# A change to a kernel

A Trainium2 kernel in raw Bass. Each change is traced through the code before it is run; then its result is given, and at the end why.

## The inputs

From the reference program:

~~~python
kernel_name = 'mk_perceiver_d1_seqx_r2_b5b8dc'
~~~

The reference program's inputs, by name, type and shape:

~~~text
x: float32 [2, 128, 2048]
ctx_4096: float32 [2, 2048, 2048]
L0_xattn_x1_scale: float32 [1]
L0_xattn_x1_zp: float32 [1]
L0_xattn_x2_scale: float32 [1]
L0_xattn_x2_zp: float32 [1]
L0_attn_Wq: float32 [2048, 2048]
L0_attn_Wkv: float32 [2048, 128]
L0_attn_Wo: float32 [2048, 2048]
L0_ffn_qweight: int32 [256, 2048]
L0_ffn_qzeros: int32 [16, 256]
L0_ffn_scales: float32 [16, 2048]
L0_ffn_bias: float32 [2048]
~~~

## The kernel

This version passes the check below. Parts that the changes do not touch are left out, as marked.

~~~python
import numpy as np
import concourse.bass as bass
from concourse import mybir
from contextlib import ExitStack
F32 = mybir.dt.float32
F32R = mybir.dt.float32r
BF16 = mybir.dt.bfloat16
U8 = mybir.dt.uint8
U16 = mybir.dt.uint16
I32 = mybir.dt.int32
ALU = mybir.AluOpType
ACT = mybir.ActivationFunctionType
AXX = mybir.AxisListType.X
P = 128
B = 2
D = 2048
KT = D // P
CH = 512
NCH = D // CH
HEADS = 32
DH = D // HEADS
GRP = 4
PAIRS = KT // GRP
UNITS = B * GRP
EPS = 1e-5
QSHIFT = 128.0
MASKED = -3.0e38
RAW = 2
SPLIT = 4
Q8 = 4
AHEAD = SPLIT
BITS = 4
GROUPSIZE = 128
QROWS = D * BITS // 32
HALVES = QROWS // P
PACK = 32 // BITS
PER_GROUP = GROUPSIZE // PACK
CTX_TILES = B * KT
GROUPS = D // GROUPSIZE
NPAIR = KT // 2
CBLK = 32
W_KV, W_Q, W_O, W_F, W_END = 0, 1, 1 + KT, 1 + 2 * KT, 1 + 3 * KT
POOL_UPPER = (W_O + 2, W_O + 3)
POOL_LOWER = (W_KV, W_O + 2, W_O + 3, W_F, W_F + 1, W_F + 2)
def slopes():
    start = 2.0 ** (-2.0 ** (-(np.log2(HEADS) - 3)))
    return [float(np.float32(start ** (i + 1))) for i in range(HEADS)]
def gemm_order(first, last):
    runs = [range(first)] + [[k] for k in range(first, KT - last)] + [range(KT - last, KT)]
    return [(k, b) for run in runs for b in range(B) for k in run]
def perceiver(nc, x, ctx_in, s1, z1, s2, z2, wq, wkv, wo, qweight, qzeros, scales, bias, out):
# ... lines 52 to 55 left out
    with ExitStack() as ec:
        def sb(name, shape, dt):
            return ec.enter_context(nc.sbuf_tensor(name, shape, dt))
        def sem(name):
            return ec.enter_context(nc.semaphore(name))
        resid = sb("resid", [P, B, D], F32)
        work = sb("work", [P, B, D], F32)
        xt_hi = sb("xt_hi", [P, KT, B * P], F32R)
        xt_lo = sb("xt_lo", [P, KT, B * P], F32R)
        raw = sb("raw", [P, RAW, D], F32)
        w_hi = sb("w_hi", [P, SPLIT, D], F32R)
        with nc.sbuf_tensor("ctx_raw", [P, Q8, D], F32) as ctx_raw:
            pass
        w_lo = sb("w_lo", [P, SPLIT, D], F32R)
        arena = sb("arena", [P, 3 * D], F32)
        alibi = sb("alibi", [P, GRP, 2, PAIRS, P], F32)
        with nc.sbuf_tensor("qt", [P, B, KT, P], F32) as qt:
            pass
        corr = sb("corr", [P, D], F32)
        corr_r = sb("corr_r", [P, D], F32R)
        kv_t = sb("kv_t", [P, B * P], F32)
        k_t = sb("k_t", [P, B * P], F32)
        v_rows = sb("v_rows", [P, B, DH], F32)
# ... lines 79 to 103 left out
        group_of = sb("group_of", [P, HALVES, P], F32R)
        rsum = sb("rsum", [P, B * P], F32R)
        part_lo = sb("part_lo", [P, 2], F32)
        one_row = sb("one_row", [P, 1], F32)
        q8 = arena[:, 0:D].bitcast(U8).rearrange("p (s n) -> p s n", s=4)
        q16 = arena[:, D:2 * D].bitcast(BF16).rearrange("p (s n) -> p s n", s=2)
        at = arena[:, 2 * D:3 * D].bitcast(BF16).rearrange("p (k m) -> p k m", k=KT)
        prob = arena[:, 0:D].rearrange("p (s n) -> p s n", s=2)
        prob_t = arena[:, D:2 * D].rearrange("p (s n) -> p s n", s=2)
        packed = arena[:, 0:2 * D].bitcast(I32).rearrange("p (h n) -> p h n", h=HALVES)
        scale_hi = arena[:, 2 * D:3 * D].bitcast(BF16).rearrange("p (h n) -> p h n", h=HALVES)
        a8 = qt[:, 0].rearrange("p k m -> p (k m)").bitcast(U8)
        a16 = qt[:, 1].rearrange("p k m -> p (k m)").bitcast(BF16).rearrange("p (b n) -> p b n", b=B)
        sel = qt[:, 0, KT // 2:KT // 2 + NCH, :]
        corr_z = qt[:, 1].rearrange("p k m -> p (k m)")
        zraw = kv_t[:].bitcast(I32)
        rsum_t = k_t[:].bitcast(F32R)
        rtmp = kv_t[:]
        scale = alibi[:].rearrange("p g a t k -> p (g a t k)").rearrange("p (h n) -> p h n", h=HALVES)
        alibi_flat = alibi[:].rearrange("p g a t k -> p g a (t k)")
        bank = ec.enter_context(nc.psum_tensor("bank", [P, 8, CH], F32))
        x_loaded = [sem(f"x_loaded{b}") for b in range(B)]
        prm_loaded = sem("prm_loaded")
        wkv_loaded = sem("wkv_loaded")
        ctx_loaded = [sem(f"ctx_loaded{s}") for s in range(Q8)]
        raw_loaded = [sem(f"raw_loaded{s}") for s in range(RAW)]
        packed_loaded = sem("packed_loaded")
        scales_loaded = sem("scales_loaded")
        corr_loaded = sem("corr_loaded")
        bias_loaded = sem("bias_loaded")
        k_dup = sem("k_dup")
        stored = sem("stored")
        idents_set = sem("idents_set")
        eps_set = sem("eps_set")
        pool_step = sem("pool_step")
        alibi_set = sem("alibi_set")
        dve_step = sem("dve_step")
        prm_set = sem("prm_set")
# ... lines 142 to 152 left out
        ctx_mm = sem("ctx_mm")
# ... lines 154 to 167 left out
        gemm_done = sem("gemm_done")
        kv_out = sem("kv_out")
        vt_done = sem("vt_done")
        v_out = sem("v_out")
        q_out = sem("q_out")
        qt_done = sem("qt_done")
        qt_out = sem("qt_out")
        score_done = sem("score_done")
        score_out = sem("score_out")
        mx_set = sem("mx_set")
        exp_done = sem("exp_done")
        prob_set = sem("prob_set")
        pt_done = sem("pt_done")
# ... lines 181 to 198 left out
        def raw_slot(w):
            return w % RAW
        def raw_arrivals(w):
            return 16 * ((w - W_Q) // RAW + 1)
        COLSUM_BANK = (4, 3)
        AT_BANK = 6
        def tr_bank(n, g):
            return g % 3 if n == 0 else 4 * (n % B) + g
        def nibble_slot(m):
            return work[:, 1, :] if m == 0 else raw[:, m % RAW, :]
        def nibble_values(m, e):
            return nibble_slot(m).bitcast(BF16).rearrange("p (n e) -> p n e", e=2)[:, :, e]
        def product_done(engine, stage, b):
            if b == 0:
                engine.wait_ge(gemm_done, stage + 1)
            else:
                engine.wait_ge(w_used, W_Q + KT * (stage + 1))
        def lower_part(engine, w):
            if w in POOL_LOWER:
                engine.wait_ge(pool_lo, POOL_LOWER.index(w) + 1)
            else:
                engine.wait_ge(split_lo, w + 1 - sum(v < w for v in POOL_LOWER))
        def upper_part(engine, w):
            engine.wait_ge(split_hi, w + 1 - sum(v < w for v in POOL_UPPER))
        @block.sync
        def _(sp):
            for i, p in enumerate((s1, z1, s2, z2)):
                sp.dma_start(prm[:, i:i + 1], p.unsqueeze(0).to_broadcast([P, 1])).then_inc(prm_loaded, 16)
            for s in range(Q8):
                sp.dma_start(ctx_raw[:, s, :], ctx_tiles[s]).then_inc(ctx_loaded[s], 16)
            sp.dma_start(resid[:, 1, :], x[1]).then_inc(x_loaded[1], 16)
            def ctx_groups(first, end):
                with sp.Fori(first, end) as g:
                    for s in range(Q8):
                        sp.wait_ge(ctx_q, g * Q8 + (s - Q8 + 1))
                        sp.dma_start(ctx_raw[:, s, :], ctx_tiles[g * Q8 + s]).then_inc(ctx_loaded[s], 16)
            ctx_groups(1, KT // Q8)
            sp.wait_ge(a8_set, 2)
            sp.dma_start(work[:, 1, :].rearrange("p (t n) -> p t n", t=KT), wkv_tile).then_inc(wkv_loaded, 16)
            ctx_groups(KT // Q8, CTX_TILES // Q8)
            for k in range(RAW):
                sp.dma_start(raw[:, raw_slot(W_Q + k), :], wq_tiles[k]).then_inc(raw_loaded[raw_slot(W_Q + k)], 16)
            def load_weight(tiles, base, k):
                lower_part(sp, base + k - RAW)
                s = raw_slot(base + k)
                sp.dma_start(raw[:, s, :], tiles[k]).then_inc(raw_loaded[s], 16)
            def weight_pairs(tiles, base, first, end):
                with sp.Fori(0, (end - first) // RAW) as g:
                    for i in range(RAW):
                        s = raw_slot(base + first + i)
                        sp.wait_ge(split_lo, g * RAW + (base + first + i - RAW))
                        sp.dma_start(raw[:, s, :], tiles[g * RAW + (first + i)]).then_inc(raw_loaded[s], 16)
            weight_pairs(wq_tiles, W_Q, 2, KT)
            sp.wait_ge(kv_out, 1)
            sp.dma_start(k_t[0:DH, :], kv_t[0:DH, :]).then_inc(k_dup, 16)
            sp.dma_start(k_t[DH:P, :], kv_t[0:DH, :]).then_inc(k_dup, 16)
            for k in range(6):
                load_weight(wo_tiles, W_O, k)
            sp.wait_ge(lo_out, 4 * 2 * B)
            sp.wait_ge(corr_zero, 1)
            for blk in range(3):
                r = slice(CBLK * blk, CBLK * blk + GROUPS)
                sp.dma_start(zraw[r, :], qzeros).then_inc(corr_loaded, 16)
                sp.dma_start(corr[r, :], scales).then_inc(corr_loaded, 16)
            for k in range(6, KT):
                load_weight(wo_tiles, W_O, k)
# ... lines 265 to 270 left out
                if k in (11, 13):
                    h = (k - 11) // 2
                    sp.dma_start(packed[:, h, :], qweight[h * P:(h + 1) * P, :]).then_inc(packed_loaded, 16)
            sp.wait_ge(corr_set, 1)
            for blk in range(2):
                sp.dma_start(corr[CBLK * blk + GROUPS:CBLK * blk + GROUPS + 1, :],
                             bias.unsqueeze(0)).then_inc(bias_loaded, 16)
            for b in range(B):
                for n in range(NCH):
                    sp.wait_ge(final_set, NCH * b + n + 1)
                    sp.dma_start(out[b, :, n * CH:(n + 1) * CH], work[:, b, n * CH:(n + 1) * CH]).then_inc(stored, 16)
            sp.wait_ge(stored, 16 * B * NCH)
        @block.gpsimd
        def _(pool):
            steps = [0]
            def link(ins):
                steps[0] += 1
                ins.then_inc(pool_step, 1)
                pool.wait_ge(pool_step, steps[0])
            link(nc.gpsimd.memset(ident[:], 0.0))
            nc.gpsimd.affine_select(out=ident[:], in_=ident[:], compare_op=ALU.not_equal, fill=1.0, base=0,
                                    pattern=[[-1, P]], channel_multiplier=1).then_inc(idents_set, 1)
            link(nc.gpsimd.memset(ident16[:], 0.0))
            nc.gpsimd.affine_select(out=ident16[:], in_=ident16[:], compare_op=ALU.not_equal, fill=1.0, base=0,
                                    pattern=[[-1, P]], channel_multiplier=1).then_inc(idents_set, 1)
            nc.gpsimd.memset(ones16[:], 1.0).then_inc(idents_set, 1)
            nc.gpsimd.memset(eps_col[:], EPS).then_inc(eps_set, 1)
            kq = kv_t[:, 0:P]
            link(nc.gpsimd.iota(kv_t[:, P:2 * P].bitcast(I32), pattern=[[1, P]], base=0, channel_multiplier=-1))
            link(nc.gpsimd.tensor_copy(kq, kv_t[:, P:2 * P].bitcast(I32)))
            sl = slopes()
            for h in range(HEADS):
                g, r = divmod(h, 2 * PAIRS)
                last = nc.gpsimd.tensor_scalar(alibi[:, g, r % 2, r // 2, :], kq, sl[h], None, ALU.mult)
            link(last)
            nc.gpsimd.affine_select(out=alibi[:].rearrange("p g a t k -> p (g a t) k"),
                                    in_=alibi[:].rearrange("p g a t k -> p (g a t) k"),
                                    compare_op=ALU.is_ge, fill=MASKED, base=0,
                                    pattern=[[0, HEADS], [-1, P]], channel_multiplier=1).then_inc(alibi_set, 1)
            wide = work[:, 1, 0:HALVES * P].rearrange("p (h c) -> p h c", h=HALVES)
            link(nc.gpsimd.memset(wide, 0.0))
            for h in range(HALVES):
                for blk in range(3):
# ... lines 314 to 318 left out
                    link(nc.gpsimd.affine_select(out=own, in_=own, compare_op=ALU.is_ge, fill=0.0,
                                                 base=PER_GROUP - 1, pattern=[[PER_GROUP, GROUPS // HALVES]],
                                                 channel_multiplier=-1))
            nc.gpsimd.tensor_copy(group_of[:], wide).then_inc(masks_set, 1)
            link(nc.gpsimd.memset(part_lo[:], 0.0))
            link(nc.gpsimd.memset(part_lo[CBLK:2 * CBLK, 0:1], -1.0))
            link(nc.gpsimd.memset(part_lo[2 * CBLK:3 * CBLK, 1:2], -1.0))
            link(nc.gpsimd.memset(one_row[:], 0.0))
            for blk in range(2):
                pool.wait_ge(masks_set, 1 + blk)
                nc.gpsimd.affine_select(out=one_row[:], in_=one_row[:], compare_op=ALU.not_equal, fill=1.0,
                                        base=-(CBLK * blk + GROUPS), pattern=[[0, 1]],
                                        channel_multiplier=1).then_inc(masks_set, 1)
            upper_part(pool, W_KV)
            pool.wait_ge(ctx_q, CTX_TILES)
            nc.gpsimd.tensor_tensor(w_lo[:, W_KV % SPLIT, :], work[:, 1, :],
                                    w_hi[:, W_KV % SPLIT, :].bitcast(F32), ALU.subtract).then_inc(pool_lo, 1)
            for w in POOL_UPPER:
                pool.wait_ge(raw_loaded[raw_slot(w)], raw_arrivals(w))
                pool.wait_ge(w_used, w - SPLIT + 1)
                nc.gpsimd.tensor_copy(w_hi[:, w % SPLIT, :], raw[:, raw_slot(w), :]).then_inc(pool_hi, 1)
                pool.wait_ge(pool_hi, POOL_UPPER.index(w) + 1)
                nc.gpsimd.tensor_tensor(w_lo[:, w % SPLIT, :], raw[:, raw_slot(w), :],
                                        w_hi[:, w % SPLIT, :].bitcast(F32), ALU.subtract).then_inc(pool_lo, 1)
            pool.wait_ge(lo_out, 4 * 2 * B)
            link(nc.gpsimd.memset(zraw.bitcast(F32), 0.0))
            nc.gpsimd.memset(corr[:], 0.0).then_inc(corr_zero, 1)
            pool.wait_ge(scale_set, HALVES)
            for w in POOL_LOWER[-3:]:
                m, e = divmod(w - W_F, 2)
                pool.wait_ge(d8_set, m + 1)
                pool.wait_ge(w_used, w - SPLIT + 1)
                nc.gpsimd.tensor_tensor(w_lo[:, w % SPLIT, :], nibble_values(m, e), scale[:, m // 4, :],
                                        ALU.mult).then_inc(pool_lo, 1)
        @block.scalar
        def _(act):
            def sqrt_of(n):
                b = n % B
                act.wait_ge(var_set, n + 1)
                nc.scalar.activation(sd[:, b:b + 1], var[:, b:b + 1], ACT.Sqrt).then_inc(sd_set, 1)
            def squares_of(n):
                b = n % B
                act.wait_ge(mean_set, n - 2)
                dump = bank[:, 4 * b:4 * b + 4, :].rearrange("p k n -> p (k n)")
                nc.scalar.activation(dump, resid[:, b, :], ACT.Square, bias=neg_mean[:, b:b + 1],
                                     accum_out=sq_sum[:, b:b + 1]).then_inc(sq_set, 1)
                act.wait_ge(sq_set, n - 2)
                nc.scalar.activation(sd[:, b:b + 1], sq_sum[:, b:b + 1], ACT.Sqrt, bias=eps_col[:],
                                     scale=1.0 / D).then_inc(sd_set, 1)
            def round_ctx(g, s):
                act.wait_ge(ctx_loaded[s], g * 16 + 16)
                nc.scalar.activation(q8[:, s], ctx_raw[:, s, :], ACT.Identity, bias=prm[:, 3:4],
                                     scale=inv[:, 2:3]).then_inc(ctx_q, 1)
            def quantise_rows(b):
                act.wait_ge(norm1, b + 1)
                nc.scalar.activation(a8[:, b * D:(b + 1) * D], work[:, b, :], ACT.Identity, bias=prm[:, 1:2],
                                     scale=inv[:, 0:1]).then_inc(a8_set, 1)
            def upper(n, g):
                b = n % B
                act.wait_ge(tr_done, 4 * (n if n < B else n - B) + g + 1)
                nc.scalar.activation(xt_hi[:, 4 * g:4 * g + 4, b * P:(b + 1) * P],
                                     bank[:, tr_bank(n, g), :].rearrange("p (t m) -> p t m", t=4),
                                     ACT.Copy).then_inc(hi_out, 1)
            def upper_w(w):
                if w == W_KV:
                    act.wait_ge(wkv_loaded, 16)
                else:
                    act.wait_ge(raw_loaded[raw_slot(w)], raw_arrivals(w))
                if w >= SPLIT:
                    act.wait_ge(w_used, w - SPLIT + 1)
                source = work[:, 1, :] if w == W_KV else raw[:, raw_slot(w), :]
                nc.scalar.activation(w_hi[:, w % SPLIT, :], source, ACT.Copy).then_inc(split_hi, 1)
# ... lines 391 to 394 left out
            def round_next(i):
                if i >= Q8:
                    act.wait_ge(ctx_c, i - Q8 + 1)
                round_ctx(i // Q8, i % Q8)
            for i in range(7):
# ... lines 400 to 403 left out
            with act.Fori(2, KT // Q8 + 1) as g:
                for s in range(Q8):
                    act.wait_ge(ctx_c, g * Q8 + (s - Q8 + 1))
                    round_ctx(g, s)
            sqrt_of(2)
# ... lines 409 to 413 left out
            with act.Fori(KT // Q8 + 2, CTX_TILES // Q8) as g:
                for s in range(Q8):
                    act.wait_ge(ctx_c, g * Q8 + (s - Q8 + 1))
                    round_ctx(g, s)
            act.wait_ge(eps_set, 1)
            upper_w(1)
            upper_w(2)
            squares_of(3)
            upper_w(3)
            for g in range(4):
                upper(1, g)
            for w in range(SPLIT, W_O):
                upper_w(w)
            def q_rows(b):
                product_done(act, 0, b)
                for n in range(NCH):
                    nc.scalar.activation(work[:, b, n * CH:(n + 1) * CH], bank[:, 4 * b + n, :],
                                         ACT.Copy).then_inc(q_out, 1)
            q_rows(0)
            upper_w(W_O)
            upper_w(W_O + 1)
            q_rows(1)
            def exps(u):
                act.wait_ge(mx_set, u + 1)
                for h in range(2 * PAIRS):
                    c = slice(h * P, (h + 1) * P)
                    ins = nc.scalar.activation(prob[:, u % 2, c], prob[:, u % 2, c], ACT.Exp,
                                               bias=neg_mx[:, u % 2, h:h + 1], accum_out=den[:, u % 2, h:h + 1])
                    if h % PAIRS == PAIRS - 1:
                        ins.then_inc(exp_done, 1)
            def probs_t_out(u):
                act.wait_ge(pt_done, 2 * u + 1)
                if u >= 2:
                    act.wait_ge(av_done, u - 1)
                nc.scalar.activation(prob_t[:, u % 2, 0:CH], bank[:, 4, :], ACT.Copy).then_inc(pt_out_act, 1)
            def heads_hi(u):
                b, g = divmod(u, GRP)
                act.wait_ge(av_done, u + 1)
                nc.scalar.activation(xt_hi[:, 4 * g:4 * g + 4, b * P:(b + 1) * P],
                                     bank[:, 6 + u % 2, :].rearrange("p (t m) -> p t m", t=4),
                                     ACT.Copy).then_inc(hi_out, 1)
            for u in range(UNITS):
                exps(u)
                if u >= 1:
                    probs_t_out(u - 1)
                if u >= 2:
                    heads_hi(u - 2)
            probs_t_out(UNITS - 1)
            heads_hi(UNITS - 2)
# ... lines 463 to 466 left out
            def less_eight(m):
                act.wait_ge(nib_set, m + 1)
                nc.scalar.activation(nibble_slot(m).bitcast(BF16), nibble_slot(m).bitcast(U16), ACT.Copy,
                                     bias=-8.0).then_inc(d8_set, 1)
            less_eight(0)
            upper_w(W_F - 1)
            act.wait_ge(bias_loaded, 16 * 2)
            nc.scalar.activation(corr_r[:], corr[:], ACT.Copy).then_inc(corr_hi, 1)
            less_eight(1)
            squares_of(4)
# ... lines 477 to 480 left out
            for g in range(4):
                upper(2 * B + 1, g)
            act.wait_ge(rs_done, 1)
            nc.scalar.activation(rsum_t, bank[:, 7, 0:B * P], ACT.Identity, bias=one_row[:]).then_inc(rs_set, 1)
            for m in range(3, NPAIR):
                less_eight(m)
        @block.vector
        def _(dve):
            steps = [0]
            def link(ins):
                steps[0] += 1
                ins.then_inc(dve_step, 1)
                dve.wait_ge(dve_step, steps[0])
            def moments(b):
                for c in range(NCH):
                    ins = nc.vector.bn_stats(stats[:, c, :], resid[:, b, c * CH:(c + 1) * CH])
                link(ins)
                link(nc.vector.bn_aggr(mv[:, b, :], stats[:].rearrange("p c s -> p (c s)")))
                nc.vector.tensor_scalar(var[:, b:b + 1], mv[:, b, 1:2], EPS, None, ALU.add).then_inc(var_set, 1)
            def mean_of(n):
                b = n % B
                link(nc.vector.reduce_sum(mv[:, b, 0:1], sums[:, b, :], AXX))
                link(nc.vector.tensor_scalar(mv[:, b, 0:1], mv[:, b, 0:1], 1.0 / D, None, ALU.mult))
                nc.vector.tensor_scalar(neg_mean[:, b:b + 1], mv[:, b, 0:1], -1.0, None,
                                        ALU.mult).then_inc(mean_set, 1)
            def variance_of(n):
                b = n % B
                dve.wait_ge(sq_set, n - 2)
                link(nc.vector.tensor_scalar(var[:, b:b + 1], sq_sum[:, b:b + 1], 1.0 / D, EPS, ALU.mult, ALU.add))
            def reciprocal_sd(n):
                b = n % B
                v, s0 = var[:, b:b + 1], sd[:, b:b + 1]
                dve.wait_ge(sd_set, n + 1)
                link(nc.vector.reciprocal(nt[:, 0:1], s0))
                link(nc.vector.tensor_tensor(nt[:, 1:2], v, nt[:, 0:1], ALU.mult))
                link(nc.vector.tensor_tensor(nt[:, 2:3], nt[:, 1:2], s0, ALU.add))
                link(nc.vector.tensor_scalar(nt[:, 3:4], nt[:, 2:3], 0.5, None, ALU.mult))
                link(nc.vector.reciprocal(rstd[:, b:b + 1], nt[:, 3:4]))
            def normalise(b):
                return nc.vector.tensor_scalar(work[:, b, :], resid[:, b, :], mv[:, b, 0:1], rstd[:, b:b + 1],
                                               ALU.subtract, ALU.mult)
            def remainder(n, g):
                b = n % B
                dve.wait_ge(hi_out, 4 * n + g + 1)
                nc.vector.tensor_tensor(xt_lo[:, 4 * g:4 * g + 4, b * P:(b + 1) * P],
                                        bank[:, tr_bank(n, g), :].rearrange("p (t m) -> p t m", t=4),
                                        xt_hi[:, 4 * g:4 * g + 4, b * P:(b + 1) * P].bitcast(F32),
                                        ALU.subtract).then_inc(lo_out, 1)
            def remainder_w(w):
                upper_part(dve, w)
                nc.vector.tensor_tensor(w_lo[:, w % SPLIT, :], raw[:, raw_slot(w), :],
                                        w_hi[:, w % SPLIT, :].bitcast(F32), ALU.subtract).then_inc(split_lo, 1)
# ... lines 533 to 544 left out
            def normalise_first(b):
                reciprocal_sd(b)
                if b == 1:
                    dve.wait_ge(masks_set, 1)
                normalise(b).then_inc(norm1, 1)
            def shift_first(b):
                dve.wait_ge(a8_set, b + 1)
                nc.vector.tensor_scalar(a16[:, b, :], a8[:, b * D:(b + 1) * D], -QSHIFT, None, ALU.add, ALU.add,
                                        accum_out=rowsum[:, b:b + 1]).then_inc(a16_set, 1)
                dve.wait_ge(a16_set, b + 1)
            def add_row_term(b):
                link(nc.vector.tensor_scalar(rowterm[:, b:b + 1], rowsum[:, b:b + 1], dif[:, 3:4], kdd[:],
                                             ALU.mult, ALU.add))
                link(nc.vector.tensor_scalar(rowterm[:, b:b + 1], rowterm[:, b:b + 1], ss[:], None, ALU.mult))
                link(nc.vector.tensor_scalar(resid[:, b, :], resid[:, b, :], rowterm[:, b:b + 1], None, ALU.add))
            def first_t_out(b):
                dve.wait_ge(at_done, b + 1)
                for h in range(2):
                    nc.vector.tensor_copy(at[:, 8 * h:8 * h + 8, b * P:(b + 1) * P],
                                          bank[:, AT_BANK + h, :].bitcast(BF16).rearrange("p (t m) -> p t m", t=8)
                                          ).then_inc(at_set, 1)
            def convert_ctx(s):
                nc.vector.tensor_scalar(q16[:, s % 2], q8[:, s], -QSHIFT, None, ALU.add).then_inc(ctx_c, 1)
            def colsums(b):
                dve.wait_ge(ctx_mm, KT * (b + 1))
                if b == 1:
                    dve.wait_ge(tr_done, 4)
                nc.vector.tensor_copy(work[:, 0, 0:CH], bank[:, COLSUM_BANK[b], :]).then_inc(colsum_out, 1)
            def first_residual(b):
                for n in range(NCH):
                    c = slice(n * CH, (n + 1) * CH)
                    dve.wait_ge(ctx_done, NCH * b + n + 1)
                    ins = nc.vector.scalar_tensor_tensor(out=resid[:, b, c], in0=bank[:, 4 * b + n, :], scalar=ss[:],
                                                         in1=resid[:, b, c], op0=ALU.mult, op1=ALU.add,
                                                         accum_out=sums[:, b, n:n + 1])
                ins.then_inc(epi1, 1)
                dve.wait_ge(epi1, b + 1)
# ... lines 582 to 587 left out
            def convert_next(i):
                dve.wait_ge(ctx_q, i + 1)
                if i >= 2:
                    dve.wait_ge(ctx_mm, i - 1)
                convert_ctx(i % Q8)
# ... lines 593 to 626 left out
            with dve.Fori(KT // Q8 + 2, CTX_TILES // Q8) as g:
                for s in range(Q8):
                    dve.wait_ge(ctx_q, g * Q8 + (s + 1))
                    dve.wait_ge(ctx_mm, g * Q8 + (s - 1))
                    convert_ctx(s)
            colsums(1)
# ... lines 633 to 644 left out
            dve.wait_ge(alibi_set, 1)
            nc.vector.tensor_copy(kv_t[:], bank[:, 7, 0:B * P]).then_inc(kv_out, 1)
            dve.wait_ge(vt_done, 1)
            nc.vector.tensor_copy(v_rows[:], bank[:, 7, B * P:B * P + B * DH].rearrange("p (b d) -> p b d", b=B)
                                  ).then_inc(v_out, 1)
            for w in range(SPLIT, W_O):
                remainder_w(w)
            def q_t_out(b):
                for g in range(4):
                    dve.wait_ge(qt_done, 4 * b + g + 1)
                    nc.vector.tensor_copy(qt[:, b, 4 * g:4 * g + 4, :],
                                          bank[:, 4 * b + g, :].rearrange("p (t m) -> p t m", t=4)).then_inc(qt_out, 1)
            def biased_scores(u):
                g = u % GRP
                dve.wait_ge(score_done, u + 1)
                if u >= 2:
                    dve.wait_ge(pt_done, 2 * (u - 1))
                for a in range(2):
                    ins = nc.vector.scalar_tensor_tensor(out=prob[:, u % 2, a * CH:(a + 1) * CH],
                                                         in0=bank[:, 2 * (u % 2) + a, :], scalar=DH ** -0.5,
                                                         in1=alibi_flat[:, g, a, :], op0=ALU.mult, op1=ALU.add)
                ins.then_inc(score_out, 1)
            def maxima(u):
                dve.wait_ge(score_out, u + 1)
                link(nc.vector.reduce_max(mx[:, u % 2, :], prob[:, u % 2].rearrange("p (h k) -> p h k", k=P), AXX))
                nc.vector.tensor_scalar(neg_mx[:, u % 2, :], mx[:, u % 2, :], -1.0, None, ALU.mult).then_inc(mx_set, 1)
            def over_sum(u):
                for a in range(2):
                    h = slice(a * PAIRS, (a + 1) * PAIRS)
                    dve.wait_ge(exp_done, 2 * u + a + 1)
                    link(nc.vector.reciprocal(rden[:, u % 2, h], den[:, u % 2, h]))
                    half = prob[:, u % 2, a * CH:(a + 1) * CH].rearrange("p (h k) -> p h k", k=P)
                    nc.vector.tensor_tensor(half, half, rden[:, u % 2, h].unsqueeze(2).to_broadcast([P, PAIRS, P]),
                                            ALU.mult).then_inc(prob_set, 1)
            def probs_t_out(u):
                dve.wait_ge(pt_done, 2 * u + 2)
                if u >= 2:
                    dve.wait_ge(av_done, u - 1)
                nc.vector.tensor_copy(prob_t[:, u % 2, CH:2 * CH], bank[:, 5, :]).then_inc(pt_out_dve, 1)
            def heads_lo(u):
                b, g = divmod(u, GRP)
                dve.wait_ge(hi_out, 4 * B + u + 1)
                nc.vector.tensor_tensor(xt_lo[:, 4 * g:4 * g + 4, b * P:(b + 1) * P],
                                        bank[:, 6 + u % 2, :].rearrange("p (t m) -> p t m", t=4),
                                        xt_hi[:, 4 * g:4 * g + 4, b * P:(b + 1) * P].bitcast(F32),
                                        ALU.subtract).then_inc(lo_out, 1)
            remainder_w(W_O)
            q_t_out(0)
            remainder_w(W_O + 1)
            biased_scores(0)
            maxima(0)
            q_t_out(1)
            for u in range(UNITS):
                if u + 1 < UNITS:
                    biased_scores(u + 1)
                if u >= 1:
                    probs_t_out(u - 1)
                if u + 1 < UNITS:
# ... lines 703 to 709 left out
            def nibbles(m):
                h, s = divmod(m, 4)
                dve.wait_ge(packed_loaded, 16 * (h + 1))
                if m >= 3:
                    lower_part(dve, W_F + 2 * (m - RAW))
                    lower_part(dve, W_F + 2 * (m - RAW) + 1)
                elif m >= 1:
                    lower_part(dve, W_F - 3 + m)
                nc.vector.tensor_scalar(nibble_slot(m).bitcast(I32), packed[:, h, :], BITS * s, 0x000F000F,
                                        ALU.logical_shift_right, ALU.bitwise_and).then_inc(nib_set, 1)
# ... lines 720 to 744 left out
            def ffn_upper(w):
                m, e = divmod(w - W_F, 2)
                dve.wait_ge(d8_set, m + 1)
                dve.wait_ge(w_used, w - SPLIT + 1)
                nc.vector.tensor_tensor(w_hi[:, w % SPLIT, :], nibble_values(m, e), scale_hi[:, m // 4, :],
                                        ALU.mult).then_inc(split_hi, 1)
            def ffn_lower(w):
                m, e = divmod(w - W_F, 2)
                nc.vector.tensor_tensor(w_lo[:, w % SPLIT, :], nibble_values(m, e), scale[:, m // 4, :],
                                        ALU.mult).then_inc(split_lo, 1)
            def second_residual(b):
                product_done(dve, 1, b)
                for n in range(NCH):
                    c = slice(n * CH, (n + 1) * CH)
                    ins = nc.vector.scalar_tensor_tensor(out=resid[:, b, c], in0=bank[:, 4 * b + n, :], scalar=1.0,
                                                         in1=resid[:, b, c], op0=ALU.mult, op1=ALU.add,
                                                         accum_out=sums[:, b, n:n + 1])
                ins.then_inc(resid2, 1)
                dve.wait_ge(resid2, b + 1)
# ... lines 764 to 805 left out
        def _(pe):
            mm = nc.tensor.matmul
            def first_transposes(b):
                pe.wait_ge(a16_set, b + 1)
                for k in range(KT):
                    ins = nc.tensor.transpose(bank[:, AT_BANK + k // 8, :].bitcast(BF16)[:, (k % 8) * P:(k % 8 + 1) * P],
                                              a16[:, b, k * P:(k + 1) * P], ident16[:])
                ins.then_inc(at_done, 1)
            def ctx_tile(b, k, slot, start, stop):
                for n in range(NCH):
                    mm(bank[:, 4 * b + n, :], at[:, k, b * P:(b + 1) * P], q16[:, slot, n * CH:(n + 1) * CH],
                       start=start, stop=False)
                if start and b == 1:
                    pe.wait_ge(epi1, 1)
                for n in range(NCH):
                    r = P // NCH * n
                    ins = mm(bank[r:r + P // NCH, COLSUM_BANK[b], :], ones16[:, 0:P // NCH],
                             q16[:, slot, n * CH:(n + 1) * CH], start=start, stop=stop)
                ins.then_inc(ctx_mm, 1)
            def ctx_pairs(b, first):
                with pe.Fori(first, KT - 1, 2) as k:
                    for s in range(2):
                        pe.wait_ge(ctx_c, k + (KT * b + 1 + s))
                        ctx_tile(b, k + s, (1 + s) % 2, False, False)
                pe.wait_ge(ctx_c, KT * (b + 1))
                ctx_tile(b, KT - 1, 1, False, True)
            def zero_point(b):
                pe.wait_ge(colsum_out, b + 1)
                for n in range(NCH):
                    mm(bank[:, 4 * b + n, :], sel[:, n, :], work[:, 0, 0:CH], start=False,
                       stop=True).then_inc(ctx_done, 1)
# ... lines 837 to 864 left out
            def keys_values():
                lower_part(pe, W_KV)
                pe.wait_ge(lo_out, 8)
                for k in range(KT):
                    c = slice(k * P, (k + 1) * P)
                    for left, right, first, last in ((w_hi, xt_hi, True, False), (w_hi, xt_lo, False, False),
                                                     (w_lo, xt_hi, False, True)):
                        ins = mm(bank[:, 7, 0:B * P], left[:, 0, c], right[:, k, :],
                                 start=first and k == 0, stop=last and k == KT - 1)
                ins.then_inc(w_used, 1)
            def q_transposes(b):
                pe.wait_ge(q_out, 4 * b + 4)
                for t in range(KT):
                    ins = nc.tensor.transpose(bank[:, 4 * b + t // 4, (t % 4) * P:(t % 4 + 1) * P],
                                              work[:, b, t * P:(t + 1) * P], ident[:])
                    if t % 4 == 3:
                        ins.then_inc(qt_done, 1)
            def value_rows():
                pe.wait_ge(kv_out, 1)
                for b in range(B):
                    ins = nc.tensor.transpose(bank[:, 7, B * P + b * DH:B * P + (b + 1) * DH],
                                              kv_t[DH:P, b * P:(b + 1) * P], ident[DH:P, DH:P])
                ins.then_inc(vt_done, 1)
# ... lines 888 to 915 left out
                lower_part(pe, W_Q + k)
                pe.wait_ge(lo_out, 4 * (b + 1))
                product(W_Q + k, k, b)
            def scores(u):
                b, g = divmod(u, GRP)
                if u == 0:
                    pe.wait_ge(qt_out, 4)
                    pe.wait_ge(k_dup, 32)
                if u == GRP:
                    pe.wait_ge(qt_out, 8)
                if u >= 2:
                    pe.wait_ge(score_out, u - 1)
                for t in range(PAIRS):
                    for a in range(2):
                        h = slice(a * DH, (a + 1) * DH)
                        ins = mm(bank[:, 2 * (u % 2) + a, t * P:(t + 1) * P], qt[h, b, PAIRS * g + t, :],
                                 k_t[h, b * P:(b + 1) * P], start=True, stop=True)
                ins.then_inc(score_done, 1)
            def probs_t(u):
                if u == 0:
                    pe.wait_ge(qt_out, 8)
                else:
                    pe.wait_ge(pt_out_act, u)
                    pe.wait_ge(pt_out_dve, u)
                for a in range(2):
                    pe.wait_ge(prob_set, 2 * u + a + 1)
                    for t in range(PAIRS):
                        h = a * PAIRS + t
                        ins = nc.tensor.transpose(bank[:, 4 + a, t * P:(t + 1) * P],
                                                  prob[:, u % 2, h * P:(h + 1) * P], ident[:])
                    ins.then_inc(pt_done, 1)
            def attend(u):
                b = u // GRP
                pe.wait_ge(pt_out_act, u + 1)
                pe.wait_ge(pt_out_dve, u + 1)
                if u >= 2:
                    pe.wait_ge(lo_out, 4 * B + u - 1)
                for a in range(2):
                    ins = mm(bank[a * DH:(a + 1) * DH, 6 + u % 2, :], v_rows[:, b, :],
                             prob_t[:, u % 2, a * CH:(a + 1) * CH], start=True, stop=True)
                ins.then_inc(av_done, 1)
            scores(0)
            scores(1)
            q_transposes(1)
            for u in range(UNITS):
                probs_t(u)
                if u + 2 < UNITS:
                    scores(u + 2)
                if u >= 1:
                    attend(u - 1)
            pe.wait_ge(score_out, UNITS)
            pe.wait_ge(lo_out, 4 * B + GRP)
            for k, b in gemm_order(AHEAD, AHEAD):
                if (k, b) == (1, 0):
                    attend(UNITS - 1)
# ... lines 971 to 976 left out
            def row_sums():
                pe.wait_ge(lo_out, 4 * 3 * B)
                for k in range(KT):
                    for part in (xt_hi, xt_lo):
                        ins = mm(bank[:, 7, 0:B * P], group_of[:, k // PACK, :], part[:, k, :],
                                 start=k == 0 and part is xt_hi, stop=k == KT - 1 and part is xt_lo)
                ins.then_inc(rs_done, 1)
# ... lines 984 to 1001 left out
_INS = ['x', 'ctx_4096', 'L0_xattn_x1_scale', 'L0_xattn_x1_zp', 'L0_xattn_x2_scale', 'L0_xattn_x2_zp',
        'L0_attn_Wq', 'L0_attn_Wkv', 'L0_attn_Wo', 'L0_ffn_qweight', 'L0_ffn_qzeros', 'L0_ffn_scales', 'L0_ffn_bias']
def kernel(**inputs):
# ... lines 1005 to 1010 left out
    for name in _INS:
        a = _np.ascontiguousarray(inputs[name])
        arrays[f"in_{name}"] = a
        args.append(nc.dram_tensor(f"in_{name}", a.shape, _mybir.dt.from_np(a.dtype), kind="ExternalInput").ap())
    args.append(nc.dram_tensor("out_x", (B, P, D), _mybir.dt.float32, kind="ExternalOutput").ap())
# ... lines 1016 to 1019 left out
~~~

## The check

Each version is built for the chip and then run in the instruction-level simulator with its race detector on. The run must end, and the outputs must be finite and agree with the reference within bounds. A version can fail by a data race, a semaphore race, a deadlock, NaN or inf, wrong values, a read of memory that it has not written, or a refusal by the build. The simulator fills memory that was never written with NaN and refuses most reads of bytes that still belong to an earlier tile.

## Change 1, to the kernel above

~~~diff
--- before.py
+++ after.py
@@ -59,6 +59,8 @@
         def sem(name):
             return ec.enter_context(nc.semaphore(name))
         resid = sb("resid", [P, B, D], F32)
+        with nc.sbuf_tensor("qt_lo", [P, B, KT, P], F32R) as qt_lo:
+            pass
         work = sb("work", [P, B, D], F32)
         xt_hi = sb("xt_hi", [P, KT, B * P], F32R)
         xt_lo = sb("xt_lo", [P, KT, B * P], F32R)
@@ -67,9 +69,14 @@
         with nc.sbuf_tensor("ctx_raw", [P, Q8, D], F32) as ctx_raw:
             pass
         w_lo = sb("w_lo", [P, SPLIT, D], F32R)
-        arena = sb("arena", [P, 3 * D], F32)
-        alibi = sb("alibi", [P, GRP, 2, PAIRS, P], F32)
-        with nc.sbuf_tensor("qt", [P, B, KT, P], F32) as qt:
+        arena = sb("arena", [P, 2 * D], F32)
+        with nc.sbuf_tensor("k_split", [P, 2, B, 2, P], F32R) as k_split:
+            pass
+        arena_end = sb("arena_end", [P, D], F32)
+        alibi = sb("alibi", [P, GRP, 2 * PAIRS, P], F32)
+        with nc.sbuf_tensor("early", [P, B, D], F32) as early:
+            pass
+        with nc.sbuf_tensor("qt_hi", [P, B, KT, P], F32R) as qt_hi:
             pass
         corr = sb("corr", [P, D], F32)
         corr_r = sb("corr_r", [P, D], F32R)
@@ -107,20 +114,20 @@
         one_row = sb("one_row", [P, 1], F32)
         q8 = arena[:, 0:D].bitcast(U8).rearrange("p (s n) -> p s n", s=4)
         q16 = arena[:, D:2 * D].bitcast(BF16).rearrange("p (s n) -> p s n", s=2)
-        at = arena[:, 2 * D:3 * D].bitcast(BF16).rearrange("p (k m) -> p k m", k=KT)
+        at = arena_end[:].bitcast(BF16).rearrange("p (k m) -> p k m", k=KT)
         prob = arena[:, 0:D].rearrange("p (s n) -> p s n", s=2)
         prob_t = arena[:, D:2 * D].rearrange("p (s n) -> p s n", s=2)
         packed = arena[:, 0:2 * D].bitcast(I32).rearrange("p (h n) -> p h n", h=HALVES)
-        scale_hi = arena[:, 2 * D:3 * D].bitcast(BF16).rearrange("p (h n) -> p h n", h=HALVES)
-        a8 = qt[:, 0].rearrange("p k m -> p (k m)").bitcast(U8)
-        a16 = qt[:, 1].rearrange("p k m -> p (k m)").bitcast(BF16).rearrange("p (b n) -> p b n", b=B)
-        sel = qt[:, 0, KT // 2:KT // 2 + NCH, :]
-        corr_z = qt[:, 1].rearrange("p k m -> p (k m)")
+        scale_hi = arena_end[:].bitcast(BF16).rearrange("p (h n) -> p h n", h=HALVES)
+        a8 = early[:, 0].bitcast(U8)
+        a16 = early[:, 1].bitcast(BF16).rearrange("p (b n) -> p b n", b=B)
+        sel = early[:, 0, D // 2:D // 2 + NCH * P].rearrange("p (n m) -> p n m", n=NCH)
+        corr_z = early[:, 1]
         zraw = kv_t[:].bitcast(I32)
         rsum_t = k_t[:].bitcast(F32R)
         rtmp = kv_t[:]
-        scale = alibi[:].rearrange("p g a t k -> p (g a t k)").rearrange("p (h n) -> p h n", h=HALVES)
-        alibi_flat = alibi[:].rearrange("p g a t k -> p g a (t k)")
+        scale = alibi[:].rearrange("p g h k -> p (g h k)").rearrange("p (h n) -> p h n", h=HALVES)
+        alibi_flat = alibi[:].rearrange("p g h k -> p g (h k)")
         bank = ec.enter_context(nc.psum_tensor("bank", [P, 8, CH], F32))
         x_loaded = [sem(f"x_loaded{b}") for b in range(B)]
         prm_loaded = sem("prm_loaded")
@@ -132,6 +139,9 @@
         corr_loaded = sem("corr_loaded")
         bias_loaded = sem("bias_loaded")
         k_dup = sem("k_dup")
+        k_zero = sem("k_zero")
+        k_hi_set = sem("k_hi_set")
+        k_lo_set = sem("k_lo_set")
         stored = sem("stored")
         idents_set = sem("idents_set")
         eps_set = sem("eps_set")
@@ -171,7 +181,8 @@
         v_out = sem("v_out")
         q_out = sem("q_out")
         qt_done = sem("qt_done")
-        qt_out = sem("qt_out")
+        qt_hi_out = sem("qt_hi_out")
+        qt_lo_out = sem("qt_lo_out")
         score_done = sem("score_done")
         score_out = sem("score_out")
         mx_set = sem("mx_set")
@@ -301,10 +312,10 @@
             sl = slopes()
             for h in range(HEADS):
                 g, r = divmod(h, 2 * PAIRS)
-                last = nc.gpsimd.tensor_scalar(alibi[:, g, r % 2, r // 2, :], kq, sl[h], None, ALU.mult)
+                last = nc.gpsimd.tensor_scalar(alibi[:, g, r, :], kq, sl[h], None, ALU.mult)
             link(last)
-            nc.gpsimd.affine_select(out=alibi[:].rearrange("p g a t k -> p (g a t) k"),
-                                    in_=alibi[:].rearrange("p g a t k -> p (g a t) k"),
+            nc.gpsimd.affine_select(out=alibi[:].rearrange("p g h k -> p (g h) k"),
+                                    in_=alibi[:].rearrange("p g h k -> p (g h) k"),
                                     compare_op=ALU.is_ge, fill=MASKED, base=0,
                                     pattern=[[0, HEADS], [-1, P]], channel_multiplier=1).then_inc(alibi_set, 1)
             wide = work[:, 1, 0:HALVES * P].rearrange("p (h c) -> p h c", h=HALVES)
@@ -333,6 +344,8 @@
             pool.wait_ge(ctx_q, CTX_TILES)
             nc.gpsimd.tensor_tensor(w_lo[:, W_KV % SPLIT, :], work[:, 1, :],
                                     w_hi[:, W_KV % SPLIT, :].bitcast(F32), ALU.subtract).then_inc(pool_lo, 1)
+            pool.wait_ge(ctx_mm, CTX_TILES)
+            nc.gpsimd.memset(k_split[:].bitcast(F32), 0.0).then_inc(k_zero, 1)
             for w in POOL_UPPER:
                 pool.wait_ge(raw_loaded[raw_slot(w)], raw_arrivals(w))
                 pool.wait_ge(w_used, w - SPLIT + 1)
@@ -424,13 +437,27 @@
                 upper(1, g)
             for w in range(SPLIT, W_O):
                 upper_w(w)
+                if w == SPLIT + 4:
+                    act.wait_ge(k_dup, 2 * 16)
+                    act.wait_ge(k_zero, 1)
+                    for a in range(2):
+                        nc.scalar.activation(k_split[a * DH:(a + 1) * DH, 0, :, a, :],
+                                             k_t[a * DH:(a + 1) * DH, :].rearrange("p (b k) -> p b k", b=B),
+                                             ACT.Copy).then_inc(k_hi_set, 1)
             def q_rows(b):
                 product_done(act, 0, b)
                 for n in range(NCH):
                     nc.scalar.activation(work[:, b, n * CH:(n + 1) * CH], bank[:, 4 * b + n, :],
                                          ACT.Copy).then_inc(q_out, 1)
+            def q_t_hi(b):
+                for g in range(4):
+                    act.wait_ge(qt_done, 4 * b + g + 1)
+                    nc.scalar.activation(qt_hi[:, b, 4 * g:4 * g + 4, :],
+                                         bank[:, 4 * b + g, :].rearrange("p (t m) -> p t m", t=4),
+                                         ACT.Copy).then_inc(qt_hi_out, 1)
             q_rows(0)
             upper_w(W_O)
+            q_t_hi(0)
             upper_w(W_O + 1)
             q_rows(1)
             def exps(u):
@@ -453,6 +480,8 @@
                                      bank[:, 6 + u % 2, :].rearrange("p (t m) -> p t m", t=4),
                                      ACT.Copy).then_inc(hi_out, 1)
             for u in range(UNITS):
+                if u == 1:
+                    q_t_hi(1)
                 exps(u)
                 if u >= 1:
                     probs_t_out(u - 1)
@@ -649,11 +678,22 @@
                                   ).then_inc(v_out, 1)
             for w in range(SPLIT, W_O):
                 remainder_w(w)
-            def q_t_out(b):
+                if w == SPLIT + 4:
+                    dve.wait_ge(k_hi_set, 2)
+                    for a in range(2):
+                        half = slice(a * DH, (a + 1) * DH)
+                        nc.vector.tensor_tensor(k_split[half, 1, :, a, :],
+                                                k_t[half, :].rearrange("p (b k) -> p b k", b=B),
+                                                k_split[half, 0, :, a, :].bitcast(F32),
+                                                ALU.subtract).then_inc(k_lo_set, 1)
+            def q_t_lo(b):
+                dve.wait_ge(qt_done, 4 * b + 4)
                 for g in range(4):
-                    dve.wait_ge(qt_done, 4 * b + g + 1)
-                    nc.vector.tensor_copy(qt[:, b, 4 * g:4 * g + 4, :],
-                                          bank[:, 4 * b + g, :].rearrange("p (t m) -> p t m", t=4)).then_inc(qt_out, 1)
+                    dve.wait_ge(qt_hi_out, 4 * b + g + 1)
+                    nc.vector.tensor_tensor(qt_lo[:, b, 4 * g:4 * g + 4, :],
+                                            bank[:, 4 * b + g, :].rearrange("p (t m) -> p t m", t=4),
+                                            qt_hi[:, b, 4 * g:4 * g + 4, :].bitcast(F32),
+                                            ALU.subtract).then_inc(qt_lo_out, 1)
             def biased_scores(u):
                 g = u % GRP
                 dve.wait_ge(score_done, u + 1)
@@ -662,7 +702,7 @@
                 for a in range(2):
                     ins = nc.vector.scalar_tensor_tensor(out=prob[:, u % 2, a * CH:(a + 1) * CH],
                                                          in0=bank[:, 2 * (u % 2) + a, :], scalar=DH ** -0.5,
-                                                         in1=alibi_flat[:, g, a, :], op0=ALU.mult, op1=ALU.add)
+                                                         in1=alibi_flat[:, g, a * CH:(a + 1) * CH], op0=ALU.mult, op1=ALU.add)
                 ins.then_inc(score_out, 1)
             def maxima(u):
                 dve.wait_ge(score_out, u + 1)
@@ -689,11 +729,11 @@
                                         xt_hi[:, 4 * g:4 * g + 4, b * P:(b + 1) * P].bitcast(F32),
                                         ALU.subtract).then_inc(lo_out, 1)
             remainder_w(W_O)
-            q_t_out(0)
+            q_t_lo(0)
             remainder_w(W_O + 1)
             biased_scores(0)
             maxima(0)
-            q_t_out(1)
+            q_t_lo(1)
             for u in range(UNITS):
                 if u + 1 < UNITS:
                     biased_scores(u + 1)
@@ -919,21 +959,22 @@
             def scores(u):
                 b, g = divmod(u, GRP)
                 if u == 0:
-                    pe.wait_ge(qt_out, 4)
-                    pe.wait_ge(k_dup, 32)
+                    pe.wait_ge(qt_lo_out, 4)
+                    pe.wait_ge(k_lo_set, 2)
                 if u == GRP:
-                    pe.wait_ge(qt_out, 8)
+                    pe.wait_ge(qt_lo_out, 8)
                 if u >= 2:
                     pe.wait_ge(score_out, u - 1)
                 for t in range(PAIRS):
-                    for a in range(2):
-                        h = slice(a * DH, (a + 1) * DH)
-                        ins = mm(bank[:, 2 * (u % 2) + a, t * P:(t + 1) * P], qt[h, b, PAIRS * g + t, :],
-                                 k_t[h, b * P:(b + 1) * P], start=True, stop=True)
+                    for q_part, part, first, last in ((qt_hi, 0, True, False), (qt_hi, 1, False, False),
+                                                      (qt_lo, 0, False, True)):
+                        ins = mm(bank[:, 2 * (u % 2) + t // 2, (t % 2) * 2 * P:(t % 2 + 1) * 2 * P],
+                                 q_part[:, b, PAIRS * g + t, :], k_split[:, part, b].rearrange("p a k -> p (a k)"),
+                                 start=first, stop=last)
                 ins.then_inc(score_done, 1)
             def probs_t(u):
                 if u == 0:
-                    pe.wait_ge(qt_out, 8)
+                    pe.wait_ge(qt_lo_out, 8)
                 else:
                     pe.wait_ge(pt_out_act, u)
                     pe.wait_ge(pt_out_dve, u)
@@ -952,15 +993,16 @@
                     pe.wait_ge(lo_out, 4 * B + u - 1)
                 for a in range(2):
                     ins = mm(bank[a * DH:(a + 1) * DH, 6 + u % 2, :], v_rows[:, b, :],
-                             prob_t[:, u % 2, a * CH:(a + 1) * CH], start=True, stop=True)
+                             prob_t[:, u % 2, :].rearrange("p (t a q) -> p a t q", t=PAIRS, a=2)[:, a],
+                             start=True, stop=True)
                 ins.then_inc(av_done, 1)
             scores(0)
             scores(1)
             q_transposes(1)
             for u in range(UNITS):
-                probs_t(u)
                 if u + 2 < UNITS:
                     scores(u + 2)
+                probs_t(u)
                 if u >= 1:
                     attend(u - 1)
             pe.wait_ge(score_out, UNITS)
~~~

### Trace

1. Hunks in the diff's order.
- `qt_lo` (F32R, 2\*16\*128\*4 = 16384 B) is allocated and released just before `work`.
- `arena` shrinks to 2\*D. `k_split` (2\*2\*2\*128\*4 = 4096 B) is released before `arena_end` (8192 B). `alibi` becomes [P, GRP, 8, P]. `early` and `qt_hi` (16384 B each) are released before `corr`.
- The views `at`, `scale_hi`, `a8`, `a16`, `sel`, `corr_z`, `scale` and `alibi_flat` are renamed onto these.
- Semaphores `k_zero`, `k_hi_set`, `k_lo_set`, `qt_hi_out` and `qt_lo_out` are new, and `qt_out` goes.
- Pool: alibi index `[:, g, r, :]`, and a `k_split` memset after `ctx_mm` reaches 32.
- Act: at w == 8 a copy into `k_split[.., 0]` behind `k_dup` and `k_zero`. `q_t_hi(0)` follows `upper_w(W_O)`, and `q_t_hi(1)` precedes `exps(1)`.
- Vector: at w == 8 a subtract into `k_split[.., 1]` behind `k_hi_set`. `q_t_lo` replaces `q_t_out`, and alibi is sliced by CH.
- PE: `scores` becomes three 256-column products per t, `attend` takes a strided moving operand, and `scores(u + 2)` moves before `probs_t(u)`.

2. Space and aliasing. `arena` plus `arena_end` is 16384 + 8192 B, equal to the old 24576 B. The released tensors sit under `work` (16384 B), `arena_end`, and `corr` with `corr_r` (8192 + 8192 B). The permanent footprint does not grow. `early` and `qt_hi` share the address of the old `qt`, so `a8`, `a16`, `sel` and `corr_z` keep their bytes.

3. `qt_lo` over `work`. Does `qt_lo[:, b]` overwrite rows that transposes still read? `q_t_lo(b)` first does `dve.wait_ge(qt_done, 4 * b + 4)`, and the fourth `qt_done` of that b comes on the last transpose reading `work[:, b, ...]`. The Trainium skill, on TensorE, says matmuls complete in program order, so all sixteen transposes are over. `qt_lo[:, 0]` does not touch `work[:, 1]`, into which `q_rows(1)` may still be writing. The next printed writer of `work[:, 1]` is `nibbles(0)`, behind `packed_loaded`. That destination replaces prob/prob_t, but some of the issuing waits are left out, so this end is not fully traceable.

4. `k_split` over `at`. The pool memset waits for `ctx_mm` at CTX_TILES = 32. Each increment sits on the last colsum matmul of a tile, after the matmuls that read `at`. The last `at` read is therefore over. The memset writes all 4096 B, so the off-diagonal halves hold 0 before `scores` reads them.

5. Shapes in `scores`. For t = 0..3 the bank is 2\*(u%2) + t//2 and the columns are (t%2)\*256 to +256, within 512. The output column order is head t\*2+a. Alibi stores r = 2t+a at `[:, g, r, :]`, so the orders agree. `attend` views prob_t as (t a q) and picks a, giving [P, 4, 128] = 512 columns in t order, which matches the old output. For part 0, `k_split[:, 0, b]` is 256 columns with K zero outside its own half, so the full 128-row contraction gives the two 64-row products.

6. Feed of the key copy. Act now runs, inside `for w in range(SPLIT, W_O)` with w = 4..16:
`if w == SPLIT + 4: act.wait_ge(k_dup, 2 * 16)`.
W_O is 17 and SPLIT + 4 is 8, so after `upper_w(8)` act halts until `k_dup` is 32. Who raises `k_dup`? Only sync, with
`sp.dma_start(k_t[0:DH, :], kv_t[0:DH, :]).then_inc(k_dup, 16)` and the matching DMA for the upper half. Both stand after `weight_pairs(wq_tiles, W_Q, 2, KT)` and `sp.wait_ge(kv_out, 1)`. The diff has no hunk in the sync block, so their place is the old one. Does sync reach them while act is halted?

7. `weight_pairs` by hand. The loop is `sp.Fori(0, (16 - 2) // 2)`, seven trips of i = 0, 1. The wait is `split_lo >= g * 2 + (1 + 2 + i - 2)` = 2g + 1 + i.
- g = 0: waits 1 and 2, loading tiles 2 and 3 (w = 3, 4).
- g = 3: waits 7 and 8, loading tiles 8 and 9 (w = 9, 10).
- g = 4: i = 0 waits for 9, loading tile 10 (w = 11).
- g = 6: waits 13 and 14, loading tiles 14 and 15 (w = 15, 16).
Sync must therefore see `split_lo` at 14 before it can issue the `k_dup` DMAs.

8. What is `split_lo` when act halts? `lower_part` for a w between 1 and 16 asks for w + 1 - 1 = w, because W_KV is done by the pool into `pool_lo`. So remainder w = 8 brings `split_lo` to 8. The ninth increment is `remainder_w(9)` on the vector engine, which begins with `upper_part(dve, 9)`, i.e. `split_hi >= 10`. `split_hi` comes from `upper_w(0..8)`, nine increments. The tenth is act's `upper_w(9)`, which stands behind the `k_dup` wait. Can the pool supply it? POOL_UPPER is (19, 20) and increments `pool_hi`, so no.

9. The vector engine halts as well. After `remainder_w(8)` it runs `dve.wait_ge(k_hi_set, 2)`, and `k_hi_set` is raised only by act's two copies behind the `k_dup` wait. So `split_lo` is held at 8 from two sides. Other printed `split_lo` writers, `ffn_lower`, come much later on the same in-order queue.

10. Does the `kv_out` placement change this? `kv_out` is raised by vector before the w = 4 loop, so that wait is satisfiable. It stands after the Fori in sync's program and does not help. The cycle is: act waits for `k_dup` 32 -> sync waits for `split_lo` 9 -> vector waits for `k_hi_set` 2 -> act. Every edge is in printed code. `product` and some PE lines are left out, but PE neither raises `k_dup` nor `split_lo` in any printed line, and the left-out lines were part of a passing count in which w maps to `split_lo` = w.

11. Could something fail before the halt? New work reached before it is the alibi writes on Pool (the same bytes in another head order), the renamed `early` and `at` views, and the `k_split` memset, closed in step 4. The memset writes F32 through a bitcast of an F32R tensor and targets SBUF, which Pool may write. The new score matmuls keep F32R on both operands and a 1 KiB output inside one 2 KiB bank. The Trainium skill says an accumulation's first matmul clears bits over the whole bank. Here each group of three closes before the next t begins, so finished columns keep their data.

12. The PE reorder. `scores(2)` waits `score_out >= 1`, raised by `biased_scores(0)`, which precedes the loop on vector. `scores(4)` waits `qt_lo_out >= 8`, from `q_t_lo(1)`, whose `qt_hi_out` comes from `q_t_hi(1)` after `exps(0)`. That chain is acyclic, though it is never reached.

13. Weighing. The three-engine wait cycle in steps 6 to 10 holds on every schedule and comes long before scores, so any doubt about `work` reuse or value accuracy ranks below it. The forecast is that the run stops, with act at `k_dup`, vector at `k_hi_set` and sync at `split_lo` 9.

Verdict before the run: it deadlocks (chance of passing: 3 in 100).

### Result

The version deadlocked.

~~~text
DeadlockException: Deadlock detected!
simulate(): machine quiescent with 16 timeline(s) still parked — deadlock:
  core 0 I-1098: parked on SemWait { wait: SyncWait { sync_type: semaphore, id: 116, ant_name: Some("k_hi_set"), wait_mode: sem_ge_imm, wait_value: Some(2), wait_reg: None }, receive_overhead_ns: 7 }
  core 0 I-2127: parked on SemWait { wait: SyncWait { sync_type: semaphore, id: 147, ant_name: Some("split_lo"), wait_mode: sem_ge_imm, wait_value: Some(9), wait_reg: None }, receive_overhead_ns: 12 }
  core 0 I-3626: parked on SemWait { wait: SyncWait { sync_type: semaphore, id: 147, ant_name: Some("split_lo"), wait_mode: sem_ge_reg, wait_value: None, wait_reg: Some("SP_tmp_162") }, receive_overhead_ns: 0 }
  core 0 I-378: parked on SemWait { wait: SyncWait { sync_type: semaphore, id: 109, ant_name: Some("raw_loaded1"), wait_mode: sem_ge_imm, wait_value: Some(160), wait_reg: None }, receive_overhead_ns: 8 }
[cut]
~~~

## Trying a fix

Steps 6 to 10 found this. I-1098 is vector at `k_hi_set` 2; I-3626 is sync's register wait on `split_lo`; I-2127, waiting for 9, is PE's `lower_part`; I-378, `raw_loaded1` 160, is pool waiting for w = 19. Act's `k_dup` line is likely in the cut part. Holding at w = 14 suffices: the last trip's waits are 13 and 14.

~~~diff
--- before.py
+++ after.py
@@ -438,5 +438,5 @@
             for w in range(SPLIT, W_O):
                 upper_w(w)
-                if w == SPLIT + 4:
+                if w == W_O - 1 - RAW:
                     act.wait_ge(k_dup, 2 * 16)
                     act.wait_ge(k_zero, 1)
@@ -679,5 +679,5 @@
             for w in range(SPLIT, W_O):
                 remainder_w(w)
-                if w == SPLIT + 4:
+                if w == W_O - 1 - RAW:
                     dve.wait_ge(k_hi_set, 2)
                     for a in range(2):
~~~

W_O - 1 - RAW is 14. Before the hold, act has issued `upper_w(14)` and vector `remainder_w(14)`, so `split_lo` reaches 14, sync leaves the seven trips and issues both key copies. Act then fills `k_split`, vector subtracts, and w = 15 and 16 follow. No count or space changes. The failing run did not reach the score path, so a race over `work` or `arena_end` with a left-out line, or a wrong value, remains the risk; the printed order there looks closed. Chance of passing: 86 in 100.

The patched version passed the check.

The run confirms that holding at w = 14 ends the deadlock and that the score path, which the failing run did not reach, passes; the patched version was not run on a chip. The patch cures the fault and keeps every part of the change. It gives up the early place of the key split, which now follows `remainder_w(14)`. By the printed waits the sync block could be mended instead, with the copies issued between two shorter `weight_pairs` calls, the first ending before tile 10, whose load waits for `split_lo` 9; this was not run.

## Why change 1 failed

A wait may stand only where what satisfies it can be issued without the waiter's own later work. Sync issues in program order, so the key copies come only after `weight_pairs` has seen its last counts, and act and vector supply those counts.

In the printed lines of the kernel before, only PE waited for `k_dup`, in `scores(0)`, and vector's loop over `w` did not wait for the copies, so sync could finish the weight loop first. By the code's semaphores a chip would hang too; not run.

The trace in hindsight. The forecast was right, and steps 6 to 9 decided it. Act's own wait on `k_dup` rests on the code, since the message is cut. One clause is false: step 11 says the score matmuls "keep F32R on both operands", but before the change `qt` and `k_t` were F32, so F32R is new there. The verdict does not rest on it.

Step 10's dismissal of PE rested partly on left-out lines. Step 3 left the later reuse of `work[:, 1]` partly open; the failing run did not reach it, and the patched version passed with that reuse in place. No second fault showed.

To carry over. When an added wait is placed inside a loop whose counts a DMA-issuing engine waits for, check that this engine does not issue the DMA which satisfies the wait only after its own waits for later trips of the same loop.
